# A change to a kernel

A Trainium2 kernel in raw Bass. Each change is traced through the code before it is run; then its result is given, and at the end why.

## The inputs

The reference program's inputs, by name, type and shape:

~~~text
L0_attn_x: float32 [4, 512, 128]
L0_attn_W_kv_down: float32 [128, 128]
L0_attn_W_k_up: float32 [128, 128]
L0_attn_W_v_up: float32 [128, 128]
L0_attn_W_q: float32 [128, 128]
L0_attn_W_q_rope: float32 [128, 32]
L0_attn_W_k_rope: float32 [128, 32]
L0_attn_W_o: float32 [128, 128]
L0_ffn_sW1: float32 [1, 128, 512]
L0_ffn_sb1: float32 [1, 512]
L0_ffn_sW2: float32 [1, 512, 128]
L0_ffn_sb2: float32 [1, 128]
L0_ffn_rW1: float32 [15, 128, 256]
L0_ffn_rb1: float32 [15, 256]
L0_ffn_rW2: float32 [15, 256, 128]
L0_ffn_rb2: float32 [15, 128]
L0_ffn_gW: float32 [128, 15]
L0_ffn_gb: float32 [15]
L0_c: float32 [4, 128]
L0_wmod: float32 [128, 768]
L1_attn_w_qkv: float32 [8, 16, 48]
L1_attn_w_proj: float32 [8, 16, 16]
L1_attn_b_proj: float32 [128]
L1_ffn_Wr: float32 [128, 8]
L1_ffn_br: float32 [8]
L1_ffn_ln_g: float32 [128]
L1_ffn_ln_b: float32 [128]
L1_ffn_W1: float32 [8, 128, 512]
L1_ffn_b1: float32 [8, 512]
L1_ffn_W2: float32 [8, 512, 128]
L1_ffn_b2: float32 [8, 128]
L1_c: float32 [4, 128]
L1_wmod: float32 [128, 768]
~~~

## The kernel

This version passes the check below. Parts that the changes do not touch are left out, as marked.

~~~python
from contextlib import ExitStack
import concourse.bass as bass
import numpy as np
from concourse import mybir
F32 = mybir.dt.float32
F32R = mybir.dt.float32r
BF16 = mybir.dt.bfloat16
I32 = mybir.dt.int32
ALU = mybir.AluOpType
ACT = mybir.ActivationFunctionType
AX = mybir.AxisListType
P = 128
NB, T, D = 4, 512, 128
NT = T // P
H, HD = 16, 8
DR = 32
NG, GH = 4, 4
E0, E1 = 15, 8
TOP = 3
CPR = 2 * E0 + 4
C1 = 4 * E1
SCALE0 = 1.0 / float(np.sqrt(HD + DR))
SCALE1 = float(HD) ** -0.5
MASKED = -1e30
EPS = 1e-5
C_ID = 0
C_RS = C_ID + P
C_SEL = C_RS + 64
C_TAB = C_SEL + 16
C_BASE = C_TAB + T
C_K = C_BASE + E1
C_LT = C_K + E1
C_IOTA = C_LT + E1 * E1
NBLK = T * NB // 256 + E1 - 1
C_N = C_IOTA + 16
B_MS, B_MT, B_TRI, B_ONE = 0, P, 2 * P, 3 * P
R_B0, R_B1 = 0, CPR
R_B2 = R_B1 + C1
R_LNG, R_LNB, R_BP = R_B2 + E1, R_B2 + E1 + 1, R_B2 + E1 + 2
R_C = R_BP + 1
R_N = R_C + 2 * NB
BLK = 256
CAP = T * NB // BLK
def constants():
# ... lines 45 to 57 left out
    c[64:P, C_TAB:C_TAB + T] = table
    c[:, C_BASE:C_BASE + E1] = np.arange(E1) * float(CAP * BLK)
    c[:, C_K:C_K + E1] = np.arange(E1) * float(BLK)
    e = np.arange(E1)
    c[:, C_LT:C_LT + E1 * E1] = (e[None, :] <= e[:, None]).astype(np.float32).reshape(-1)
    c[:, C_IOTA:C_IOTA + 16] = np.arange(16)
    b = c[:, C_N:]
    b[:, B_MS:B_MS + P] = np.where(p[None, :] > p[:, None], MASKED, 0)
    b[:, B_MT:B_MT + P] = np.where(p[:, None] > p[None, :], MASKED, 0)
    b[:, B_TRI:B_TRI + P] = p[:, None] < p[None, :]
    b[:, B_ONE:B_ONE + P] = 1.0
    return c
class Signal:
    def __init__(self, sem, keys):
        self.sem, self.keys, self.left = sem, list(keys), set(keys)
        self.value = {key: n + 1 for n, key in enumerate(self.keys)}
        assert len(self.value) == len(self.keys)
    def by(self, ins, key):
        self.left.remove(key)
        ins.then_inc(self.sem, 1)
        return ins
    def wait_ge(self, eng, key):
        eng.wait_ge(self.sem, self.value[key])
        if eng.engine == mybir.EngineType.SP:
            eng.nop(nofuse=True)
class Steps:
    def __init__(self, eng, sem):
        self.eng, self.sem, self.n = eng, sem, 0
    def step(self, ins):
        ins.then_inc(self.sem, 1)
        self.n += 1
        self.eng.wait_ge(self.sem, self.n)
NSU, NQ = 8 * 4 * NG, 4 * NG * NT
STAGES = 2 * NB
def s_table(L):
    at = {q: [] for q in range(-1, NQ)}
    for G in range(4 * NG):
        spread = (((-5, (0, 1, 2)), (-4, (3, 4, 5)), (-3, (6, 7))), ((-6, (0, 1)), (-5, (2, 3)), (-4, (4, 5)), (-3, (6, 7))))[L]
        for q, ns in spread:
            at[max(4 * G + q, -1)] += [8 * G + n for n in ns]
    return at
S_AT = [s_table(L) for L in range(2)]
TABLE = [{(0, "b"): ["P.ns"], (0, "d"): ["T.ot3", "P.na"], (1, "b"): ["P.n1", "P.n2"], (1, "d"): ["T.on", "P.n3"],
# ... lines 101 to 112 left out
LEAD = [["P.ns", "P.na", "P.n1", "P.n2", "P.n3", "P.ne", "P.ln1", "P.rp", "P.q", "P.rs", "P.k", "P.v"], []]
UNITS = CPR // 2
DEPTH = 3
DSTEPS = NB * UNITS + DEPTH + 3
BESIDE = {0: ["T.ot3"], 1: ["T.on"], 2: ["T.proj"], 3: ["T.ns"], 4: ["T.na"], 5: ["T.n1", "T.n2"], 6: ["T.n3"], 7: ["T.ne"],
# ... lines 118 to 123 left out
DRAIN = ["T.ot3", "T.on", "T.proj", "T.ns", "T.na", "T.n1", "T.n2", "T.n3", "T.ne", "T.ln2", "T.hs", "T.lg", "T.ha", "T.m1",
         "T.ex", "T.m2", "T.m3", "T.rt1", "T.rt2", "T.rk", "T.he"]
MISC = ["ot0", "ot1", "ot2", "ot3", "on", "proj", "ln2", "lg", "gt", "rk", "mt0", "mt1", "mt2", "mt3",
        "ln1", "rp", "rs", "q", "k", "v", "xy0", "xy1", "xy2", "xy3", "tb0", "tb1", "tb2", "tb3", "wo0", "wo1"]
def named(entry, a, to):
    kind, _, name = entry.rpartition(".")
    b = a + {"T": -1, "P": 1, "": 0}[kind]
    name = entry if name in ("ns", "na", "n1", "n2", "n3", "ne") else name
    return [(name, b)] if to[0] <= b < to[1] else []
def beside_quad(a, q, place):
    entries = TABLE[a // NB].get((q, place), [])
    first = [("wo0", 0)] if (a, q, place) == (0, 1, "d") else []
    lo = a // NB * NB
    return first + [part for entry in entries for part in named(entry, a, (lo, lo + NB))]
def beside_unit(v):
    return [part for entry in BESIDE.get(v, [])
            for part in named(entry, NB if entry[:2] == "T." else NB - 1, (NB - 1, NB + 1))]
def lead_parts(L):
    return [part for entry in LEAD[L] for part in named(entry, NB * L - 1, (0, STAGES))]
def drain_parts():
    return [part for entry in DRAIN for part in named(entry, STAGES, (0, STAGES))]
def every_part():
    out = []
    for L in range(2):
        out += lead_parts(L) + [("mt0", NB * L)]
        for a in range(NB * L, NB * L + NB):
            for q in range(4 * NG):
                out += beside_quad(a, q, "b") + beside_quad(a, q, "d")
        out += [part for v in range(DSTEPS) for part in beside_unit(v)] if L == 0 else drain_parts()
    return out
EVERY = every_part()
def order_of(*names):
    return [part for part in EVERY if part[0] in names]
def build(nc, a, out):
    ctx = ExitStack()
    with ctx:
        def sem(name):
            return ctx.enter_context(nc.semaphore(name))
        def sig(name, keys):
            return Signal(sem(name), keys)
        cursor = [16512]
        def put(name, shape, dt=F32, at=None):
            size = int(np.prod(shape[1:])) * (2 if dt == BF16 else 4)
            if at is None:
                at, cursor[0] = cursor[0], cursor[0] + (size + 63) // 64 * 64
            return nc.alloc_sbuf_tensor_at(name, shape, dt, offset=at)
        def room(size):
            at, cursor[0] = cursor[0], cursor[0] + size
            return at
        KB = 1024
        cst = put("cst", [P, C_N])
# ... lines 175 to 183 left out
        w_q = [put(f"w_q{L}", [P, P]) for L in range(2)]
        w_k1 = put("w_k1", [P, P])
        w_abs = put("w_abs", [P, 256])
        w_rope = put("w_rope", [P, P])
        w_qkv = put("w_qkv", [P, 3 * D])
# ... lines 189 to 201 left out
        hl = put("hl", [P, 4, T])
# ... lines 203 to 236 left out
        raw = put("raw", [P, 512], at=at_ring + 6 * KB)
# ... lines 238 to 249 left out
        xt = put("xt", [P, BLK], at=at_h + 12 * KB)
        at_op = room(48 * KB)
        q_op0 = put("q_op0", [P, 3 * GH, T], at=at_op)
        k_op0 = put("k_op0", [P, 3 * GH, T], at=at_op + 24 * KB)
        hid_hi = put("hid_hi", [P, 2, 2, T], at=at_op)
        hid_lo = put("hid_lo", [P, 2, 2, T], at=at_op + 8 * KB)
        q_op1 = put("q_op1", [P, 2, NG, T], at=at_op + 16 * KB)
        k_op1 = put("k_op1", [P, 2, NG, T], at=at_op + 32 * KB)
        xb = put("xb", [P, 3, 2, D], at=at_op)
        xt_hi = put("xt_hi", [P, 2, BLK], at=at_op + 3 * KB)
        xt_lo = put("xt_lo", [P, 2, BLK], at=at_op + 5 * KB)
        yt = put("yt", [P, 2, BLK], at=at_op + 7 * KB)
        yb = put("yb", [P, 2, 2, D], at=at_op + 9 * KB)
        hid1 = put("hid1", [P, 2, 4, BLK], at=at_op + 11 * KB)
# ... lines 264 to 269 left out
        pairs = [ctx.enter_context(nc.psum_tensor(f"pair{i}", [P, 2, T], F32)) for i in range(2)]
        singles = [ctx.enter_context(nc.psum_tensor(f"single{i}", [P, T], F32)) for i in range(2)]
        p_o = ctx.enter_context(nc.psum_tensor("p_o", [P, T], F32))
        p_m = ctx.enter_context(nc.psum_tensor("p_m", [P, T], F32))
        xs = nc.dram_tensor("xs", (80 * BLK, D), F32).ap()
# ... lines 275 to 277 left out
        st_full, exp_done = sig("st_full", exps), sig("exp_done", exps)
# ... lines 279 to 283 left out
        full, taken = sig("misc_full", misc), sig("misc_taken", misc)
        before = dict(zip(misc[1:], misc))
# ... lines 286 to 291 left out
        units = list(range(NB * UNITS))
# ... lines 293 to 295 left out
        g_hi, g_lo, y_step = sig("g_hi", units), sig("g_lo", units), sig("y_step", units)
# ... lines 297 to 318 left out
        PIECE0 = [(which, lo, min(lo + 8, hi)) for which in range(2) for first, hi in ((0, 2 * E0), (2 * E0, CPR)) for lo in range(first, hi, 8)]
        PIECE1 = [(which, e) for which in range(2) for e in range(0, E1, 2)]
        staged0 = [sem(f"staged0_{k}") for k in range(4)]
        staged1 = [sem(f"staged1_{k}") for k in range(2)]
        split0, split1 = sig("split0", list(range(len(PIECE0)))), sig("split1", list(range(len(PIECE1))))
        head_rows = [sem(f"head_rows{s}") for s in range(3)]
        head_rows1 = [sem(f"head_rows1_{s}") for s in range(2)]
        rope_rows = sem("rope_rows")
        m_rows = sem("m_rows")
        zeroed, scattered, stored = (sem(n) for n in ("zeroed", "scattered", "stored"))
        gathered = [sem(f"gathered{r}") for r in range(NB)]
        k_ones = sem("k_ones")
        block = ctx.enter_context(nc.Block())
        def r32(ap):
            return ap.bitcast(F32R)
        def apart(eng):
            eng.nop(nofuse=True)
        def col(L, j, r):
            return modT[:, L, j, r:r + 1]
        def x_row(r):
            return x[:, r, :, :].rearrange("p t d -> p (t d)")
        def tiles(ap):
            return ap.rearrange("p (t n) -> p t n", t=NT)
        in_units = {part for v in range(DSTEPS) for part in beside_unit(v)}
        def bank(part):
            return singles[0] if part in in_units else p_m
        acc = [p_o, p_m, p_o, p_m]
        M_ROWS, H_ROWS, H1_ROWS, R_ROWS = 32, 16 * 6, 16 * 24, 16 * 6
        TERM = [(0, 0, 1), (0, 1, 0)]
        PERM = [lambda ap: ap.rearrange("p (g j d) -> p g d j", g=NG, j=GH), lambda ap: ap.rearrange("p (g j d) -> p j d g", g=NG, j=GH)]
        PERMED = [lambda ap: ap.rearrange("p (g d j) -> p g d j", g=NG, d=HD), lambda ap: ap.rearrange("p (j d g) -> p j d g", j=GH, d=HD)]
        @block.sync
        def _(sp):
            def load(i, dst, src):
                sp.dma_start(dst, src).then_inc(loads[i], 16)
                n_load[i] += 16
            def one(ap):
                return ap.rearrange("(a d) -> a d", a=1)
            load(0, cst[:, :], a["const"][:, 0:C_N])
# ... lines 358 to 370 left out
            def expert0(n):
                which, lo, hi = PIECE0[n]
                if n >= 4:
                    split0.wait_ge(sp, n - 4)
                dst = stage0[:, n % 4, 0:hi - lo, :]
                if lo == 2 * E0:
                    src = a["L0_ffn_sW1"][0] if which == 0 else a["L0_ffn_sW2"][0].rearrange("(c p) d -> p c d", p=P)
                    dst = dst.rearrange("p c n -> p (c n)") if which == 0 else dst
                elif which == 0:
                    src = a["L0_ffn_rW1"][lo // 2:hi // 2].rearrange("e d f -> d e f")
                    dst = dst.rearrange("p (e c) n -> p e (c n)", c=2)
                else:
                    src = a["L0_ffn_rW2"][lo // 2:hi // 2].rearrange("e (c p) d -> p (e c) d", p=P)
                sp.dma_start(dst, src).then_inc(staged0[n % 4], 16)
            def expert1(n):
                which, e = PIECE1[n]
                if n >= 2:
                    split1.wait_ge(sp, n - 2)
                else:
                    y_step.wait_ge(sp, units[-1])
                dst = stage1[:, n % 2, :, :]
                if which == 0:
                    src = a["L1_ffn_W1"][e:e + 2].rearrange("e d f -> d e f")
                    dst = dst.rearrange("p (e c) n -> p e (c n)", c=4)
                else:
                    src = a["L1_ffn_W2"][e:e + 2].rearrange("e (c p) d -> p (e c) d", p=P)
                sp.dma_start(dst, src).then_inc(staged1[n % 2], 16)
            def rope_dma(r):
                taken.wait_ge(sp, ("rs", r))
                if r:
                    rope_set.wait_ge(sp, 4 * r - 2)
                for w in range(2):
                    for t in range(3):
                        sp.dma_start(qk_rope[DR * t:DR * (t + 1), w, :], rope_hl[DR * w:DR * (w + 1), TERM[w][t], :]).then_inc(rope_rows, 16)
            def head_dma(G):
                r, g, s = G // NG, G % NG, G % 3
                if G >= 3:
                    exp_done.wait_ge(sp, (0, 16 * (G - 3) + 15))
                elif G == 0:
                    sp.wait_ge(pool_set, 4)
                    apart(sp)
                for w, part in enumerate(("q", "k")):
                    taken.wait_ge(sp, (part, r))
                    for t in range(3):
                        sp.dma_start((q_op0, k_op0)[w][96 + HD * t:96 + HD * (t + 1), GH * s:GH * s + GH, :],
                                     hl[32 * g:32 * g + 32, 2 * w + TERM[w][t], :]).then_inc(head_rows[s], 16)
            def head1_dma(a_, w):
                taken.wait_ge(sp, (("q", "k")[w], a_))
                if a_ >= NB + 2:
                    exp_done.wait_ge(sp, (1, 64 * (a_ - NB - 1) - 1))
                elif w == 0:
                    sp.wait_ge(k_ones, 1)
                    apart(sp)
                for j in range(GH):
                    for t in range(3):
                        sp.dma_start((q_op1, k_op1)[w][32 * j + HD * t:32 * j + HD * (t + 1), a_ % 2, :, :],
                                     hl[32 * j:32 * j + 32, 2 * w + TERM[w][t], :]).then_inc(head_rows1[a_ % 2], 16)
            def m_dma(L, G):
                taken.wait_ge(sp, (f"mt{G % NG}", NB * L + G // NG))
                for part in range(2):
                    if L == 0:
                        dst = q_op0[96 + 24 + part:96 + 25 + part, GH * (G % 3):GH * (G % 3) + GH, :]
                    else:
                        dst = q_op1[24 + part:P:32, G // NG % 2, G % NG, :]
                    sp.dma_start(dst, mT[GH * NT * part:GH * NT * (part + 1), :]).then_inc(m_rows, 16)
            for n in range(2):
                expert0(n)
            rope_dma(0)
            for G in range(3):
                head_dma(G)
# ... lines 441 to 460 left out
            for r in range(NB):
                G = NG * r
# ... lines 463 to 477 left out
                    head_dma(G + 5)
                    m_dma(0, G + 4)
                    head_dma(G + 6)
            for n in range(10):
                sp.dma_start(xs[2048 * n:2048 * (n + 1), :].rearrange("(p b) d -> p b d", p=P),
                             zero[:, :].unsqueeze(1).broadcast_to([P, 16, D])).then_inc(zeroed, 16)
            head1_dma(NB, 0)
            head1_dma(NB, 1)
            expert1(0)
            expert1(1)
            m_dma(1, 0)
            for r in range(NB):
                G = NG * r
                m_dma(1, G + 1)
                if r == 0:
                    expert1(2)
                    expert1(3)
                if r < NB - 1:
                    head1_dma(NB + r + 1, 0)
                m_dma(1, G + 2)
                if r < NB - 1:
                    head1_dma(NB + r + 1, 1)
                if r == 0:
                    expert1(4)
                    expert1(5)
                m_dma(1, G + 3)
                if r == 0:
                    expert1(6)
                    expert1(7)
                if r < NB - 1:
                    m_dma(1, G + 4)
            blocks_of = xs.rearrange("(b p t) d -> p b (t d)", t=2, p=P)
            table_ready.wait_ge(sp, 0)
            sp.wait_ge(scattered, 16 * NB * NT)
            apart(sp)
            where = {}
            for n in range(NBLK + 3):
                if n < NBLK:
# ... lines 516 to 528 left out
        def _(pool):
            steps = Steps(pool, pool_step)
            pool.memset(w_out[1][:, :], 0.0)
            pool.memset(w_qkv[:, :], 0.0).then_inc(pool_set, 1)
            pool.wait_ge(loads[3], n_load[3])
            half = DR // 2
            pool.tensor_copy(PERMED[0](rhs_abs[:, 0:P]), PERM[0](raw[:, 2 * P:3 * P]))
            pool.tensor_copy(rhs_abs[:, 2 * P + DR:2 * P + DR + half], rhs_abs[:, 2 * P + half:2 * P + DR])
            pool.tensor_copy(rhs_abs[:, 2 * P + DR + half:2 * P + 2 * DR], rhs_abs[:, 2 * P:2 * P + half]).then_inc(pool_set, 1)
            pool.tensor_scalar(PERMED[0](w_q[0][:, :]), PERM[0](raw[:, 0:P]), SCALE0, None, ALU.mult)
            pool.tensor_copy(w_rope[:, DR:DR + half], w_rope[:, half:DR])
            pool.tensor_copy(w_rope[:, DR + half:2 * DR], w_rope[:, 0:half]).then_inc(pool_set, 1)
            pool.wait_ge(pool_set, 3)
            pool.memset(k_op0[96:P, :, :], 1.0).then_inc(pool_set, 1)
            pool.wait_ge(pool_set, 4)
            pool.memset(vaug[:, :, :, :, HD:HD + 1], 1.0)
# ... lines 545 to 552 left out
            def rope_copy(G):
                r, s = G // NG, G % 3
                pool.wait_ge(rope_rows, R_ROWS * (r + 1))
                if G >= 3:
                    exp_done.wait_ge(pool, (0, 16 * (G - 3) + 15))
                apart(pool)
                dst = slice(GH * s, GH * s + GH)
                pool.tensor_copy(r32(q_op0[0:96, dst, :]), qk_rope[:, 0:1, :].broadcast_to([96, GH, T]))
                rope_set.by(pool.tensor_copy(r32(k_op0[0:96, dst, :]), qk_rope[:, 1:2, :].broadcast_to([96, GH, T])), G)
            def weights0(n):
                which, lo, hi = PIECE0[n]
                pool.wait_ge(staged0[n % 4], 16 * (n // 4 + 1))
                src = stage0[:, n % 4, 0:hi - lo, :]
                steps.step(pool.tensor_copy(r32(w0[:, which, 0, lo:hi, :]), src))
                split0.by(pool.tensor_tensor(r32(w0[:, which, 1, lo:hi, :]), src, w0[:, which, 0, lo:hi, :], ALU.subtract), n)
            def weights1(n):
                which, e = PIECE1[n]
                pool.wait_ge(staged1[n % 2], 16 * (n // 2 + 1))
                src = stage1[:, n % 2, :, :].rearrange("p (e c) n -> p e (c n)", c=4)
                hi, lo = (w1[:, which, part, e:e + 2, :, :].rearrange("p e c n -> p e (c n)") for part in range(2))
                steps.step(pool.tensor_copy(r32(hi), src))
                split1.by(pool.tensor_tensor(r32(lo), src, hi, ALU.subtract), n)
# ... lines 575 to 578 left out
            rope_copy(4)
            for n in range(8, len(PIECE0)):
                weights0(n)
            rope_copy(5)
            rope_copy(6)
            pool.wait_ge(loads[4], n_load[4])
            pool.tensor_scalar(PERMED[1](w_q[1][:, :]), PERM[1](w_qkv[:, 0:D]), SCALE1, None, ALU.mult)
            pool.tensor_copy(PERMED[1](w_k1[:, :]), PERM[1](w_qkv[:, D:2 * D]))
            pool.wait_ge(cols_ready, 1)
            pool.tensor_copy(b_cols[:, :, 0:4], cols[:, R_B1:R_B1 + C1].rearrange("p (e c) -> p e c", c=4))
            pool.tensor_copy(b_cols[:, :, 4:5], cols[:, R_B2:R_B2 + E1].unsqueeze(2)).then_inc(pool_set, 1)
            for G in (8, 9, 10, 12, 13, 14):
                rope_copy(G)
            exp_done.wait_ge(pool, (0, GH * NQ - 1))
            pool.memset(k_op1[:, :, :, :], 1.0).then_inc(k_ones, 1)
            def add_bias(s):
                xn_ready.wait_ge(pool, ("P.ne", s))
                taken.wait_ge(pool, ("tb3", NB - 1))
                apart(pool)
                bias_added.by(pool.tensor_tensor(x[:, s - NB, :, :], x[:, s - NB, :, :],
                                                 tabs[:, 3, s - NB:s - NB + 1, :].broadcast_to([P, NT, D]), ALU.add), s)
            def modulate(s):
                xn_ready.wait_ge(pool, ("T.ne", s))
                if s > NB:
                    xn3_ready.wait_ge(pool, ("he", s - 1))
                else:
                    rope_set.wait_ge(pool, 14)
                apart(pool)
                r = s - NB
                steps.step(pool.tensor_tensor(h_tok[:, :, :], xn[:, :, :], tabs[:, 0, r:r + 1, :].broadcast_to([P, NT, D]), ALU.mult))
                htok_ready.by(pool.tensor_tensor(h_tok[:, :, :], h_tok[:, :, :], tabs[:, 1, r:r + 1, :].broadcast_to([P, NT, D]), ALU.add), s)
            def scatter(s):
                if s == NB:
                    pool.wait_ge(zeroed, 160)
                xn3_ready.wait_ge(pool, ("he", s))
                taken.wait_ge(pool, ("rk", s))
                apart(pool)
                for t in range(NT):
                    pool.indirect_dma_start(xs, bass.IndirectOffsetOnAxis(ap=idx[:, s - NB, t:t + 1], axis=0),
                                            xn3[:, t, :], None).then_inc(scattered, 16)
            for s in range(NB, STAGES):
                add_bias(s)
                if s == NB:
                    for n in range(len(PIECE1)):
                        weights1(n)
                else:
                    modulate(s - 1)
                    scatter(s - 1)
            modulate(STAGES - 1)
            scatter(STAGES - 1)
            table_ready.wait_ge(pool, 0)
            exp_done.wait_ge(pool, (1, GH * NQ - 1))
            pv_done.wait_ge(pool, (1, NQ - 1))
            apart(pool)
            w_of = w1[:, :, :, :, :, :].rearrange("p w s e c n -> p (w s) e (c n)")
# ... lines 634 to 643 left out
            for r in range(NB):
                for t in range(NT):
                    pool.indirect_dma_start(yg[:, r, t, :], None, xs, bass.IndirectOffsetOnAxis(ap=idx[:, r, t:t + 1], axis=0)).then_inc(gathered[r], 16)
        @block.scalar
        def _(act):
# ... lines 649 to 656 left out
            def take(part, ins):
                taken.by(ins, part)
            def part(name, s):
# ... lines 660 to 666 left out
                elif name == "ln1":
                    take(key, act.activation(hT[:, :], src[:, :], ACT.Identity, bias=col(L, 0, r), scale=col(L, 1, r)))
                elif name == "ln2":
                    take(key, act.activation(hF[:, :], src[:, :], ACT.Identity, bias=col(L, 3, r), scale=col(L, 4, r)))
                elif name in ("q", "k"):
                    if s > NB:
                        act.wait_ge(head_rows1[(s - 1) % 2], H1_ROWS * ((s - 1 - NB) // 2 + 1))
                    elif s:
                        for u in range(3):
                            act.wait_ge(head_rows[u], H_ROWS * len([G for G in range(4 * s) if G % 3 == u]))
                    apart(act)
                    w = ("q", "k").index(name)
                    hi_ready.by(act.activation(r32(hl[:, 2 * w, :]), src[:, :], ACT.Copy), key)
                elif name == "rs":
                    if s:
                        act.wait_ge(rope_rows, R_ROWS * s)
                        apart(act)
                    hi_ready.by(act.activation(r32(rope_hl[:, 0, :]), src[0:64, :], ACT.Copy), key)
# ... lines 685 to 693 left out
                elif name == "ex":
                    logits_ready.wait_ge(act, ("lg", s))
                    E = (E0, E1)[L]
                    rt_exp.by(act.activation(pr[:, :, 0:E], lg[:, :, 0:E], ACT.Exp), key)
                elif name == "hin":
                    taken.wait_ge(act, ("ln2", s))
                    split0.wait_ge(act, len(PIECE0) - 1)
                    apart(act)
                    h_hi_ready.by(act.activation(r32(h[:, r, 0, :]), hF[:, :], ACT.Copy), key)
# ... lines 703 to 706 left out
            def out_rows(L, G):
                pv_done.wait_ge(act, (L, NT * (G + 1) - 1))
                if G:
                    full.wait_ge(act, (f"ot{(G - 1) % NG}", NB * L + (G - 1) // NG))
                if G % NG == 0 and G:
                    full.wait_ge(act, ("proj", NB * L + G // NG - 1))
                apart(act)
                oT_ready.by(act.activation(oT[:, :], p_o[:, :], ACT.Copy), (L, G))
            def exp(L, Q, j):
                n = GH * Q + j
                lo = P * (Q % NT) if L == 0 else 0
                st_full.wait_ge(act, (L, n))
                if j == 0 and Q >= 2:
                    pv_done.wait_ge(act, (L, Q - 2))
                exp_done.by(act.activation(ring[:, n % 8, lo:T], singles[n % 2][:, lo:T], ACT.Exp), (L, n))
            def attention(s):
                L = s // NB
                for q in range(4 * NG):
                    Q = 4 * NG * (s % NB) + q
# ... lines 726 to 734 left out
            def dense():
                for v in range(DSTEPS):
# ... lines 737 to 750 left out
                    if 1 <= v <= len(units):
# ... lines 752 to 756 left out
                        if i >= 2:
                            y_step.wait_ge(act, i - 2)
                        apart(act)
                        k = 2 * (i % DEPTH)
                        g_hi.by(act.activation(r32(hid_hi[:, i % 2, :, :]), ring[:, k:k + 2, :], ACT.Copy), i)
                    done = v - DEPTH - UNITS + 1
                    if done >= 0 and done % UNITS == 0:
                        r = done // UNITS
                        y_step.wait_ge(act, UNITS * (r + 1) - 1)
                        if r:
                            full.wait_ge(act, (f"xy{r - 1}", NB - 1))
# ... lines 768 to 774 left out
                def rounded_rows(n):
                    xt_full.wait_ge(act, n)
                    if n >= 2:
                        e_full.wait_ge(act, n - 2)
                    apart(act)
                    xh_ready.by(act.activation(r32(xt_hi[:, n % 2, :]), singles[0][:, 0:BLK], ACT.Identity,
                                               bias=cols[:, R_LNB:R_LNB + 1], scale=cols[:, R_LNG:R_LNG + 1]), n)
# ... lines 782 to 796 left out
                def result(n):
                    z_full.wait_ge(act, n)
                    if n >= 2:
                        act.wait_ge(yb_out[n % 2], 16 * (n // 2))
                    apart(act)
                    yb_ready.by(act.activation(yb[:, n % 2, :, :].rearrange("p t d -> p (t d)"), singles[1][:, 0:BLK],
                                               ACT.Copy), n)
# ... lines 804 to 823 left out
        def _(pe):
            ident = cst[:, C_ID:C_ID + P]
            tri, ones = bfc[:, B_TRI:B_TRI + P], bfc[:, B_ONE:B_ONE + P]
            pe.wait_ge(loads[0], n_load[0])
            pe.transpose(p_m[:, 0:R_N], rows[:, :], cst[0:R_N, C_ID:C_ID + R_N]).then_inc(cols_full, 1)
            pe.wait_ge(loads[3], n_load[3])
            pe.transpose(singles[0][:, 0:P], raw[:, P:2 * P], ident).then_inc(kvd_full, 1)
            pe.wait_ge(silu_ready, 1)
            pe.wait_ge(loads[2], n_load[2])
# ... lines 833 to 840 left out
            def turn(dst, src):
                for t in range(NT):
                    ins = pe.transpose(dst[:, P * t:P * (t + 1)], src[:, t, :], ident)
                return ins
            def part(name, s):
# ... lines 846 to 850 left out
                if key in before:
                    taken.wait_ge(pe, before[key])
                if name[:2] == "ot":
                    oT_ready.wait_ge(pe, (L, NG * r + int(name[2])))
# ... lines 855 to 906 left out
                full.by(ins, key)
            def scores(L, dst, lhs, rhs, lhs_lo, lo, hi, diagonal, mask):
                ins = pe.matmul(dst[:, lo:hi], r32(lhs[:, lhs_lo:lhs_lo + P]), r32(rhs[:, lo:hi]), start=True, stop=L == 1)
                if L == 0:
                    ins = pe.matmul(dst[:, diagonal:diagonal + P], id_bf[:, :], bfc[:, mask:mask + P], start=False, stop=True)
                return ins
            def operands(L, G, j, K):
                if L == 0:
                    n = GH * (G % 3) + j
                    return q_op0[0:96 + K, n, :], k_op0[0:96 + K, n, :]
                return tuple(op[32 * j:32 * j + K, G // NG % 2, G % NG, :] for op in (q_op1, k_op1))
            def max_unit(L, m):
                G, p, qt = m // 8, m // 4 % 2, m % 4
                if m % 8 == 0:
                    if L == 0:
                        pe.wait_ge(head_rows[G % 3], H_ROWS * (G // 3 + 1))
                        rope_set.wait_ge(pe, G if G % NG < 3 else G - 1)
                        if G == 0:
                            pe.wait_ge(pool_set, 4)
                            pe.wait_ge(dve_set, 1)
                    elif G % NG == 0:
                        pe.wait_ge(head_rows1[G // NG % 2], H1_ROWS * (G // (2 * NG) + 1))
                if m >= 2:
                    s_taken.wait_ge(pe, (L, m - 2))
                elif L:
                    gelu_done.wait_ge(pe, units[-1])
                hi = T if L else max(2 * P, P * (qt + 1))
                for i in range(2):
                    qs, ks = operands(L, G, 2 * p + i, 24)
                    ins = scores(L, pairs[m % 2][:, i, :], qs, ks, P * qt, 0, hi, P * qt, B_MS)
                s_full.by(ins, (L, m))
            def exp_unit(L, Q, j):
                n, G, kc = GH * Q + j, Q // NT, Q % NT
                if n % 16 == 0:
                    pe.wait_ge(m_rows, M_ROWS * (4 * NG * L + G + 1))
                if n >= 2:
                    exp_done.wait_ge(pe, (L, n - 2))
                elif n == 0 and L:
                    taken.wait_ge(pe, ("xy3", NB - 1))
                elif n == 1 and L:
                    gated.wait_ge(pe, routed[-1])
# ... lines 948 to 950 left out
            def values(L, Q):
                G, kc = Q // NT, Q % NT
                exp_done.wait_ge(pe, (L, GH * Q + GH - 1))
                if Q == 0:
                    taken.wait_ge(pe, ("v", NB * L))
                    if L:
                        y_evac.wait_ge(pe, 2)
# ... lines 958 to 964 left out
            def attention(s):
                L = s // NB
                for q in range(4 * NG):
                    Q = 4 * NG * (s % NB) + q
                    waiting = list(S_AT[L][Q])
                    for j in range(GH):
                        exp_unit(L, Q, j)
# ... lines 972 to 982 left out
            def lead(L):
                for name, b in lead_parts(L):
                    part(name, b)
                for i, m in enumerate(S_AT[L][-1]):
                    max_unit(L, m)
                    if i == 8:
                        part("mt0", NB * L)
            def dense():
# ... lines 991 to 1004 left out
                def spread_gate(v):
                    r, e = v // UNITS, v % UNITS
                    at = slice(32 * r, 32 * r + 32)
                    if e == 0:
                        taken.wait_ge(pe, ("gt", r))
                        exp_done.wait_ge(pe, (0, GH * NQ - 1))
                    if v:
                        gated.wait_ge(pe, routed[routed.index(v) - 1])
                    spread.by(pe.matmul(singles[1][:, :], r32(sel[at, e:e + 1].broadcast_to([32, P])), r32(gateT[at, :]), start=True, stop=True), v)
                def second(v):
                    r, u = v // UNITS, v % UNITS
                    dst = acc[r]
                    if u == 0:
                        if r == 0:
                            oT_ready.wait_ge(pe, (0, 4 * NG - 1))
                        elif r == 1:
                            taken.wait_ge(pe, ("ot2", NB - 1))
                        else:
                            y_evac.wait_ge(pe, r - 2)
# ... lines 1024 to 1033 left out
                    y_step.by(ins, v)
                split0.wait_ge(pe, len(PIECE0) - 1)
                for v in range(DSTEPS):
                    if v < len(units):
# ... lines 1038 to 1046 left out
            def expert_blocks():
                def rows_in(n):
                    pe.wait_ge(xb_in[n % 3], 16 * (n // 3 + 1))
                    if n == 0:
                        exp_done.wait_ge(pe, (1, GH * NQ - 1))
                    if n >= 1:
                        xl_ready.wait_ge(pe, n - 1)
                    for t in range(2):
                        lo = P * t
                        ins = pe.transpose(singles[0][:, lo:lo + P], xb[:, n % 3, t, :], ident)
                    xt_full.by(ins, n)
# ... lines 1058 to 1071 left out
                def second_layer(n):
                    e_lo.wait_ge(pe, n)
                    if n >= 2:
                        yt_ready.wait_ge(pe, n - 2)
                    dst = (p_o, p_m)[n % 2][:, 0:BLK]
                    for c in range(4):
                        hi, lo = (r32(wst[:, n % 2, 2 + half, P * c:P * (c + 1)]) for half in range(2))
                        pe.matmul(dst, hi, r32(hid1_hi[:, n % 2, c, :]), start=(c == 0), stop=False)
                        pe.matmul(dst, hi, r32(hid1_lo[:, n % 2, c, :]), start=False, stop=False)
                        ins = pe.matmul(dst, lo, r32(hid1_hi[:, n % 2, c, :]), start=False, stop=(c == 3))
                    y_full.by(ins, n)
                def rows_out(n):
                    yt_ready.wait_ge(pe, n)
                    if n >= 1:
                        yb_ready.wait_ge(pe, n - 1)
                    for t in range(2):
                        lo = P * t
                        ins = pe.transpose(singles[1][:, lo:lo + P], yt[:, n % 2, P * t:P * (t + 1)], ident)
                    z_full.by(ins, n)
                oT_ready.wait_ge(pe, (1, 4 * NG - 1))
                taken.wait_ge(pe, misc[-1])
                rows_in(0)
                for n in range(NBLK + 2):
# ... lines 1095 to 1113 left out
        def _(dve):
# ... lines 1115 to 1121 left out
            dve.wait_ge(cols_ready, 1)
            dve.tensor_tensor(silu[:, 0, :], silu[:, 1, :], cols[:, R_C:R_C + 2 * NB], ALU.mult).then_inc(silu_ready, 1)
            def norm_stats(k, src):
                apart(dve)
                for t in range(NT):
                    ins = dve.bn_stats(stats[k][:, t, :], src[:, t, :])
                step(ins)
            def norm_seed(k):
                apart(dve)
                for t in range(NT):
                    ins = dve.bn_aggr(mv[k][:, t, :], stats[k][:, t, :])
                step(ins)
                v, y = nwt[k][:, 0, :], nwt[k][:, 1, :]
                step(dve.tensor_scalar(v, mv[k][:, :, 1], EPS, None, ALU.add))
                step(dve.tensor_scalar(y.bitcast(I32), v.bitcast(I32), -0.5, float(0x5F3759DF), ALU.mult, ALU.add))
            def newton(k):
                v, y, z = nwt[k][:, 0, :], nwt[k][:, 1, :], nwt[k][:, 2, :]
                step(dve.scalar_tensor_tensor(out=z, in0=y, scalar=-0.5, in1=y, op0=ALU.mult, op1=ALU.mult))
                step(dve.tensor_tensor(z, z, v, ALU.mult))
                step(dve.scalar_tensor_tensor(out=y, in0=z, scalar=1.5, in1=y, op0=ALU.add, op1=ALU.mult))
            def norm_end(k, src, dst):
                for t in range(NT):
                    ins = dve.tensor_scalar(dst[:, t, :], src[:, t, :], mv[k][:, t, 0:1], nwt[k][:, 1, t:t + 1], ALU.subtract, ALU.mult)
                return ins
            def modulation():
                dve.wait_ge(mod_full, 1)
                step(dve.tensor_copy(modT[:, :, :, :].rearrange("p l j b -> p (l j b)"), p_o[:, 0:12 * NB]))
                dve.memset(p_o[:, :], 0.0)
                gg = modT[:, :, 2:6:3, :]
                step(dve.tensor_scalar(guard[:, :, :, :], gg, 0.0, 2.0, ALU.is_ge, ALU.mult))
                step(dve.scalar_tensor_tensor(out=gg, in0=gg, scalar=-1.0, in1=gg, op0=ALU.mult, op1=ALU.max))
                step(dve.tensor_scalar(gg, gg, 0.25, None, ALU.max))
                step(dve.scalar_tensor_tensor(out=gg, in0=guard[:, :, :, :], scalar=-1.0, in1=gg, op0=ALU.add, op1=ALU.mult))
                dve.tensor_scalar(bpga[:, :], modT[:, 1, 2, :], cols[:, R_BP:R_BP + 1], None, ALU.mult)
                dve.tensor_scalar(modT[:, :, 1, :], modT[:, :, 1, :], 1.0, None, ALU.add)
                dve.tensor_scalar(modT[:, :, 4, :], modT[:, :, 4, :], 1.0, None, ALU.add).then_inc(mod_ready, 1)
            def take(key, ins):
                taken.by(ins, key)
            def part(name, s):
# ... lines 1161 to 1169 left out
                def wide(ap):
                    return ap.unsqueeze(2).broadcast_to([P, NT, E])
# ... lines 1172 to 1208 left out
                elif name in ("wo0", "wo1"):
                    dve.wait_ge(loads[4], n_load[4])
                    L = int(name[2])
# ... lines 1212 to 1289 left out
            def max_unit(L, m):
                G, p, qt = m // 8, m // 4 % 2, m % 4
                s_full.wait_ge(dve, (L, m))
                hi = T if L else P * (qt + 1)
                s_taken.by(dve.tensor_reduce(mneg[:, G % 2, qt, 2 * p:2 * p + 2], pairs[m % 2][:, :, 0:hi],
                                             axis=AX.X, op=ALU.max, negate=True), (L, m))
                if m % 8 == 7:
                    s_taken.wait_ge(dve, (L, m))
                    n = G - 1
                    if n >= 0:
                        full.wait_ge(dve, (f"mt{n % NG}", NB * L + n // NG))
                        apart(dve)
                    turned = mneg[:, G % 2, :, :].rearrange("p q j -> p j q")
                    step(dve.tensor_copy(r32(mrow[:, 0, :, :]), turned))
                    m_split.by(dve.tensor_tensor(r32(mrow[:, 1, :, :]), turned, mrow[:, 0, :, :], ALU.subtract), (L, G))
# ... lines 1305 to 1326 left out
            def attention(s):
                L = s // NB
                for q in range(4 * NG):
                    waiting = S_AT[L][4 * NG * (s % NB) + q]
                    for m in waiting[0:1]:
                        max_unit(L, m)
                    for name, b in beside_quad(s, q, "b"):
                        part(name, b)
                    for m in waiting[1:]:
                        max_unit(L, m)
                    for name, b in beside_quad(s, q, "d"):
                        part(name, b)
# ... lines 1339 to 1353 left out
            def block_table():
                N = NBLK
# ... lines 1356 to 1376 left out
                def low_rows(n):
                    xh_ready.wait_ge(dve, n)
                    if n >= 2:
                        e_full.wait_ge(dve, n - 2)
                    apart(dve)
                    step(dve.tensor_scalar(xt[:, :], singles[0][:, 0:BLK], cols[:, R_LNG:R_LNG + 1],
                                           cols[:, R_LNB:R_LNB + 1], ALU.mult, ALU.add))
                    xl_ready.by(dve.tensor_tensor(r32(xt_lo[:, n % 2, :]), xt[:, :], xt_hi[:, n % 2, :], ALU.subtract), n)
                def low_hidden(n):
                    e_hi.wait_ge(dve, n)
                    if n >= 2:
                        y_full.wait_ge(dve, n - 2)
                    apart(dve)
                    e_lo.by(dve.tensor_tensor(r32(hid1_lo[:, n % 2, :, :]), hid1[:, n % 2, :, :], hid1_hi[:, n % 2, :, :], ALU.subtract), n)
                def result(n):
                    y_full.wait_ge(dve, n)
                    if n >= 2:
                        z_full.wait_ge(dve, n - 2)
                    apart(dve)
                    yt_ready.by(dve.tensor_scalar(yt[:, n % 2, :], (p_o, p_m)[n % 2][:, 0:BLK], b_blk[:, n % 2, 4:5], None, ALU.add), n)
# ... lines 1397 to 1427 left out
_INS = ['L0_attn_x', 'L0_attn_W_kv_down', 'L0_attn_W_k_up', 'L0_attn_W_v_up', 'L0_attn_W_q', 'L0_attn_W_q_rope',
# ... lines 1429 to 1432 left out
def kernel(**inputs):
# ... lines 1434 to 1437 left out
    for name in _INS:
        arrays[f"in_{name}_dram"] = v = np.ascontiguousarray(inputs[name])
        args[name] = nc.dram_tensor(f"in_{name}_dram", v.shape, mybir.dt.from_np(v.dtype), kind="ExternalInput").ap()
    arrays["const_dram"] = c = constants()
    args["const"] = nc.dram_tensor("const_dram", c.shape, F32, kind="ExternalInput").ap()
    out = nc.dram_tensor("out_dram", (NB, T, D), F32, kind="ExternalOutput").ap()
# ... lines 1444 to 1447 left out
~~~

## The check

Each version is built for the chip and then run in the instruction-level simulator with its race detector on. The run must end, and the outputs must be finite and agree with the reference within bounds. A version can fail by a data race, a semaphore race, a deadlock, NaN or inf, wrong values, a read of memory that it has not written, or a refusal by the build. The simulator fills memory that was never written with NaN and refuses most reads of bytes that still belong to an earlier tile.

## Change 1, to the kernel above

~~~diff
--- before.py
+++ after.py
@@ -31,8 +31,9 @@
 C_K = C_BASE + E1
 C_LT = C_K + E1
 C_IOTA = C_LT + E1 * E1
+C_HM = C_IOTA + 16
 NBLK = T * NB // 256 + E1 - 1
-C_N = C_IOTA + 16
+C_N = C_HM + GH
 B_MS, B_MT, B_TRI, B_ONE = 0, P, 2 * P, 3 * P
 R_B0, R_B1 = 0, CPR
 R_B2 = R_B1 + C1
@@ -61,6 +62,8 @@
     e = np.arange(E1)
     c[:, C_LT:C_LT + E1 * E1] = (e[None, :] <= e[:, None]).astype(np.float32).reshape(-1)
     c[:, C_IOTA:C_IOTA + 16] = np.arange(16)
+    for j in range(GH):
+        c[:, C_HM + j] = ((p < 96) & (p % GH == j)) | (p == 96 + j) | (p == 96 + GH + j)
     b = c[:, C_N:]
     b[:, B_MS:B_MS + P] = np.where(p[None, :] > p[:, None], MASKED, 0)
     b[:, B_MT:B_MT + P] = np.where(p[:, None] > p[None, :], MASKED, 0)
@@ -253,8 +256,9 @@
         k_op0 = put("k_op0", [P, 3 * GH, T], at=at_op + 24 * KB)
         hid_hi = put("hid_hi", [P, 2, 2, T], at=at_op)
         hid_lo = put("hid_lo", [P, 2, 2, T], at=at_op + 8 * KB)
-        q_op1 = put("q_op1", [P, 2, NG, T], at=at_op + 16 * KB)
-        k_op1 = put("k_op1", [P, 2, NG, T], at=at_op + 32 * KB)
+        k_op1 = put("k_op1", [P, 4 * GH, T], at=at_op)
+        q_op1 = put("q_op1", [P, NG, T], at=at_op + 32 * KB)
+        k_stk = put("k_stk", [P, NG, T], at=at_op + 40 * KB)
         xb = put("xb", [P, 3, 2, D], at=at_op)
         xt_hi = put("xt_hi", [P, 2, BLK], at=at_op + 3 * KB)
         xt_lo = put("xt_lo", [P, 2, BLK], at=at_op + 5 * KB)
@@ -322,7 +326,8 @@
         staged1 = [sem(f"staged1_{k}") for k in range(2)]
         split0, split1 = sig("split0", list(range(len(PIECE0)))), sig("split1", list(range(len(PIECE1))))
         head_rows = [sem(f"head_rows{s}") for s in range(3)]
-        head_rows1 = [sem(f"head_rows1_{s}") for s in range(2)]
+        head_rows1 = [sem(f"head_rows1_{g}") for g in range(NG)]
+        k_masked = sig("k_masked", list(range(4 * NG)))
         rope_rows = sem("rope_rows")
         m_rows = sem("m_rows")
         zeroed, scattered, stored = (sem(n) for n in ("zeroed", "scattered", "stored"))
@@ -343,10 +348,12 @@
         def bank(part):
             return singles[0] if part in in_units else p_m
         acc = [p_o, p_m, p_o, p_m]
-        M_ROWS, H_ROWS, H1_ROWS, R_ROWS = 32, 16 * 6, 16 * 24, 16 * 6
+        M_ROWS, H_ROWS, R_ROWS = 32, 16 * 6, 16 * 6
         TERM = [(0, 0, 1), (0, 1, 0)]
-        PERM = [lambda ap: ap.rearrange("p (g j d) -> p g d j", g=NG, j=GH), lambda ap: ap.rearrange("p (g j d) -> p j d g", g=NG, j=GH)]
-        PERMED = [lambda ap: ap.rearrange("p (g d j) -> p g d j", g=NG, d=HD), lambda ap: ap.rearrange("p (j d g) -> p j d g", j=GH, d=HD)]
+        def by_head(ap):
+            return ap.rearrange("p (g j d) -> p g d j", g=NG, j=GH)
+        def by_dim(ap):
+            return ap.rearrange("p (g d j) -> p g d j", g=NG, d=HD)
         @block.sync
         def _(sp):
             def load(i, dst, src):
@@ -414,24 +421,25 @@
                     for t in range(3):
                         sp.dma_start((q_op0, k_op0)[w][96 + HD * t:96 + HD * (t + 1), GH * s:GH * s + GH, :],
                                      hl[32 * g:32 * g + 32, 2 * w + TERM[w][t], :]).then_inc(head_rows[s], 16)
-            def head1_dma(a_, w):
-                taken.wait_ge(sp, (("q", "k")[w], a_))
-                if a_ >= NB + 2:
-                    exp_done.wait_ge(sp, (1, 64 * (a_ - NB - 1) - 1))
-                elif w == 0:
+            def head1_dma(G):
+                r, g = G // NG, G % NG
+                if G >= NG:
+                    exp_done.wait_ge(sp, (1, 16 * (G - NG) + 15))
+                elif G == 0:
                     sp.wait_ge(k_ones, 1)
                     apart(sp)
-                for j in range(GH):
+                for w, part in enumerate(("q", "k")):
+                    taken.wait_ge(sp, (part, NB + r))
                     for t in range(3):
-                        sp.dma_start((q_op1, k_op1)[w][32 * j + HD * t:32 * j + HD * (t + 1), a_ % 2, :, :],
-                                     hl[32 * j:32 * j + 32, 2 * w + TERM[w][t], :]).then_inc(head_rows1[a_ % 2], 16)
+                        sp.dma_start((q_op1, k_stk)[w][32 * t:32 * (t + 1), g, :],
+                                     hl[32 * g:32 * g + 32, 2 * w + TERM[w][t], :]).then_inc(head_rows1[g], 16)
             def m_dma(L, G):
                 taken.wait_ge(sp, (f"mt{G % NG}", NB * L + G // NG))
                 for part in range(2):
                     if L == 0:
                         dst = q_op0[96 + 24 + part:96 + 25 + part, GH * (G % 3):GH * (G % 3) + GH, :]
                     else:
-                        dst = q_op1[24 + part:P:32, G // NG % 2, G % NG, :]
+                        dst = q_op1[96 + GH * part:96 + GH * (part + 1), G % NG, :]
                     sp.dma_start(dst, mT[GH * NT * part:GH * NT * (part + 1), :]).then_inc(m_rows, 16)
             for n in range(2):
                 expert0(n)
@@ -481,8 +489,8 @@
             for n in range(10):
                 sp.dma_start(xs[2048 * n:2048 * (n + 1), :].rearrange("(p b) d -> p b d", p=P),
                              zero[:, :].unsqueeze(1).broadcast_to([P, 16, D])).then_inc(zeroed, 16)
-            head1_dma(NB, 0)
-            head1_dma(NB, 1)
+            for g in range(NG):
+                head1_dma(g)
             expert1(0)
             expert1(1)
             m_dma(1, 0)
@@ -492,11 +500,9 @@
                 if r == 0:
                     expert1(2)
                     expert1(3)
-                if r < NB - 1:
-                    head1_dma(NB + r + 1, 0)
                 m_dma(1, G + 2)
                 if r < NB - 1:
-                    head1_dma(NB + r + 1, 1)
+                    head1_dma(G + 4)
                 if r == 0:
                     expert1(4)
                     expert1(5)
@@ -505,7 +511,10 @@
                     expert1(6)
                     expert1(7)
                 if r < NB - 1:
+                    head1_dma(G + 5)
                     m_dma(1, G + 4)
+                    head1_dma(G + 6)
+                    head1_dma(G + 7)
             blocks_of = xs.rearrange("(b p t) d -> p b (t d)", t=2, p=P)
             table_ready.wait_ge(sp, 0)
             sp.wait_ge(scattered, 16 * NB * NT)
@@ -532,10 +541,10 @@
             pool.memset(w_qkv[:, :], 0.0).then_inc(pool_set, 1)
             pool.wait_ge(loads[3], n_load[3])
             half = DR // 2
-            pool.tensor_copy(PERMED[0](rhs_abs[:, 0:P]), PERM[0](raw[:, 2 * P:3 * P]))
+            pool.tensor_copy(by_dim(rhs_abs[:, 0:P]), by_head(raw[:, 2 * P:3 * P]))
             pool.tensor_copy(rhs_abs[:, 2 * P + DR:2 * P + DR + half], rhs_abs[:, 2 * P + half:2 * P + DR])
             pool.tensor_copy(rhs_abs[:, 2 * P + DR + half:2 * P + 2 * DR], rhs_abs[:, 2 * P:2 * P + half]).then_inc(pool_set, 1)
-            pool.tensor_scalar(PERMED[0](w_q[0][:, :]), PERM[0](raw[:, 0:P]), SCALE0, None, ALU.mult)
+            pool.tensor_scalar(by_dim(w_q[0][:, :]), by_head(raw[:, 0:P]), SCALE0, None, ALU.mult)
             pool.tensor_copy(w_rope[:, DR:DR + half], w_rope[:, half:DR])
             pool.tensor_copy(w_rope[:, DR + half:2 * DR], w_rope[:, 0:half]).then_inc(pool_set, 1)
             pool.wait_ge(pool_set, 3)
@@ -582,15 +591,16 @@
             rope_copy(5)
             rope_copy(6)
             pool.wait_ge(loads[4], n_load[4])
-            pool.tensor_scalar(PERMED[1](w_q[1][:, :]), PERM[1](w_qkv[:, 0:D]), SCALE1, None, ALU.mult)
-            pool.tensor_copy(PERMED[1](w_k1[:, :]), PERM[1](w_qkv[:, D:2 * D]))
+            pool.tensor_scalar(by_dim(w_q[1][:, :]), by_head(w_qkv[:, 0:D]), SCALE1, None, ALU.mult)
+            pool.tensor_copy(by_dim(w_k1[:, :]), by_head(w_qkv[:, D:2 * D]))
             pool.wait_ge(cols_ready, 1)
             pool.tensor_copy(b_cols[:, :, 0:4], cols[:, R_B1:R_B1 + C1].rearrange("p (e c) -> p e c", c=4))
             pool.tensor_copy(b_cols[:, :, 4:5], cols[:, R_B2:R_B2 + E1].unsqueeze(2)).then_inc(pool_set, 1)
             for G in (8, 9, 10, 12, 13, 14):
                 rope_copy(G)
             exp_done.wait_ge(pool, (0, GH * NQ - 1))
-            pool.memset(k_op1[:, :, :, :], 1.0).then_inc(k_ones, 1)
+            pool.memset(k_stk[96:P, :, :], 1.0).then_inc(k_ones, 1)
+            pool.wait_ge(k_ones, 1)
             def add_bias(s):
                 xn_ready.wait_ge(pool, ("P.ne", s))
                 taken.wait_ge(pool, ("tb3", NB - 1))
@@ -616,14 +626,43 @@
                 for t in range(NT):
                     pool.indirect_dma_start(xs, bass.IndirectOffsetOnAxis(ap=idx[:, s - NB, t:t + 1], axis=0),
                                             xn3[:, t, :], None).then_inc(scattered, 16)
+            def mask(G):
+                g = G % NG
+                pool.wait_ge(head_rows1[g], H_ROWS * (G // NG + 1))
+                if G >= 4:
+                    exp_done.wait_ge(pool, (1, 16 * (G - 4) + 15))
+                elif G == 2:
+                    y_step.wait_ge(pool, units[-1])
+                apart(pool)
+                for j in range(GH):
+                    ins = pool.tensor_scalar(r32(k_op1[0:104, GH * ((G + 2) % 4) + j, :]), k_stk[0:104, g, :],
+                                             cst[0:104, C_HM + j:C_HM + j + 1], None, ALU.mult)
+                k_masked.by(ins, G)
+            for G in range(3):
+                mask(G)
             for s in range(NB, STAGES):
+                G = NG * (s - NB)
                 add_bias(s)
+                mask(G + 3)
                 if s == NB:
-                    for n in range(len(PIECE1)):
+                    for n in range(0, 4):
                         weights1(n)
                 else:
                     modulate(s - 1)
+                if s < STAGES - 1:
+                    mask(G + 4)
+                if s == NB:
+                    for n in range(4, 6):
+                        weights1(n)
+                if s < STAGES - 1:
+                    mask(G + 5)
+                if s == NB:
+                    for n in range(6, len(PIECE1)):
+                        weights1(n)
+                else:
                     scatter(s - 1)
+                if s < STAGES - 1:
+                    mask(G + 6)
             modulate(STAGES - 1)
             scatter(STAGES - 1)
             table_ready.wait_ge(pool, 0)
@@ -670,7 +709,8 @@
                     take(key, act.activation(hF[:, :], src[:, :], ACT.Identity, bias=col(L, 3, r), scale=col(L, 4, r)))
                 elif name in ("q", "k"):
                     if s > NB:
-                        act.wait_ge(head_rows1[(s - 1) % 2], H1_ROWS * ((s - 1 - NB) // 2 + 1))
+                        for g in range(NG):
+                            act.wait_ge(head_rows1[g], H_ROWS * (s - NB))
                     elif s:
                         for u in range(3):
                             act.wait_ge(head_rows[u], H_ROWS * len([G for G in range(4 * s) if G % 3 == u]))
@@ -914,7 +954,8 @@
                 if L == 0:
                     n = GH * (G % 3) + j
                     return q_op0[0:96 + K, n, :], k_op0[0:96 + K, n, :]
-                return tuple(op[32 * j:32 * j + K, G // NG % 2, G % NG, :] for op in (q_op1, k_op1))
+                rows_in = 96 if K == 24 else 104
+                return q_op1[0:rows_in, G % NG, :], k_op1[0:rows_in, GH * ((G + 2) % 4) + j, :]
             def max_unit(L, m):
                 G, p, qt = m // 8, m // 4 % 2, m % 4
                 if m % 8 == 0:
@@ -924,8 +965,8 @@
                         if G == 0:
                             pe.wait_ge(pool_set, 4)
                             pe.wait_ge(dve_set, 1)
-                    elif G % NG == 0:
-                        pe.wait_ge(head_rows1[G // NG % 2], H1_ROWS * (G // (2 * NG) + 1))
+                    else:
+                        k_masked.wait_ge(pe, G)
                 if m >= 2:
                     s_taken.wait_ge(pe, (L, m - 2))
                 elif L:
~~~

### Trace

1. The diff, in order.
- Constants: `C_HM`, GH = 4 columns, `C_N` 816 → 820; `constants()` fills the mask.
- SBUF: `k_op1` [128,16,512] at at_op+0; `q_op1` [128,4,512] at +32 KB; new `k_stk` at +40 KB.
- Semaphores: `head_rows1` one per g (4), new `k_masked` with 16 keys; `H1_ROWS` gone.
- `PERM`/`PERMED` become `by_head`/`by_dim`.
- SP: `head1_dma(G)` per group, `m_dma` rows 96..103, new issue order.
- Pool: layer-1 weights reordered, `k_stk` ones, `mask(G)` woven among `add_bias`, `weights1`, `modulate`, `scatter`.
- ACT: q/k waits. PE: `operands`, and the wait in `max_unit`.

2. Arithmetic. `by_dim` places head j of group g, dim d, in row 32g+4d+j. `head1_dma` copies `hl[32*g:32*g+32, ...]` to rows 32t..32t+31, so p % 4 == j picks head j in all three terms. The mask zeroes other heads in K, and the unmasked Q meets zeros there. `m_dma` puts 16×128 = 2048 elements of `mT` into four rows of 512: row 96+j is the high part of head j, 100+j the low. The mask keeps exactly those two, multiplied by the ones of `k_stk[96:P]`. K == 24 reads rows 0..95; otherwise 104. The caller's K in `exp_unit` is left out. Head 4g+j is the same grouping as under the old permutation. Values hold.

3. Space and aliases. `k_op1` is 16·512·4 = 32 KB, `q_op1` 8 KB, `k_stk` 8 KB: 48 KB, the room reserved. `cst` goes from 3264 to 3280 bytes, padded 3328; 64 bytes of growth, total not formable. Slots are (G+2)%4: G=0 at 16 KB, G=1 at 24 KB, G=2 at 0 (over `hid_hi`), G=3 at 8 KB (over `hid_lo`). Do G=2 and 3 overwrite dense operands? `elif G == 2: y_step.wait_ge(pool, units[-1])` precedes both, and PE's last `y_step` follows its hid reads. G=0, 1, `k_stk` and `q_op1` lie over `q_op0`/`k_op0`; Pool's `exp_done` (0, last) wait and SP's `k_ones` wait stand between. Closed.

4. Who writes what is read. `k_stk` rows 96..103: memset, followed by `pool.wait_ge(k_ones, 1)`. Rows 0..95: six DMAs per group of 16 = 96 = `H_ROWS`; `mask(G)` waits for 96·(G//4+1), which also covers the q rows. PE then waits for `k_masked` G, so q rows reach it transitively. `q_op1` rows 96..103 are read only in `exp_unit`, after `m_rows`. `cst` columns: Pool has waited for `cols_ready`, whose chain begins at PE's `loads[0]` wait (the writer of `cols_ready` is left out; `head_rows1` depends on PE anyway). No unwritten byte.

5. Pool operands. `tensor_scalar` reads 104 partitions from 0 with a [104,1] scalar, SBUF only; the Trainium skill bars only PSUM from this engine. Output is bitcast to F32R, and 0/1 factors keep rounded values exact. Four instructions, one increment on the last: does it cover the first three? The GPSIMD page says each core takes its own 16 partitions; the queue is FIFO per core, and completion needs all eight cores. The four have no mutual dependency. Closed.

6. Reuse. `mask(4)` writes slot 2 again after `exp_done` (1,15); exp units are the last PE readers of group 0, and PE matmuls complete in program order. `mask(15)` waits for (1,191), the end of group 11, same slot. `head1_dma(4)` overwrites `q_op1[:,0]` and `k_stk[:,0]` after the same (1,15), which follows `mask(0)` through `k_masked`. `m_dma(1,4)` comes after `head1_dma(4)` on SP, so row 96's old reader is gone.

7. Semaphore race on `head_rows1`? ACT at s=5 waits for 96 on all four, at s=6 for 192. `head1_dma(4)` issues three q copies once q of 5 is taken, possibly before ACT's k wait of 96. That value was already reached at ACT's own q wait, so later increments cannot satisfy it early. With k first, the q copies still lie after both. For Pool, the next round on one g needs `exp_done` of the previous group, which follows Pool's wait. Closed by ordering.

8. Deadlock, first trips. Pool: masks 0,1,2, `add_bias(4)`, mask 3, pieces 0–3, mask 4, pieces 4,5, mask 5, pieces 6,7, mask 6. SP: head1 0–3, pieces 0,1, m 0, m 1, pieces 2,3 (need splits 0,1), m 2, head1 4, pieces 4,5 (splits 2,3), m 3, pieces 6,7 (splits 4,5), head1 5, m 4, head1 6, 7. Does mask 5 precede something SP needs for head1 5? Splits 4 and 5 come before mask 5. Mask 4 needs head1 4, issued after piece 3 only. No cycle. `add_bias(4)` needs `P.ne` 4, a dense-side part.

9. Against PE. Group G's max starts at Q = 4G−6: G=4 at 10, G=5 at 14, G=7 at 22, G=8 at 26. Mask 7 needs group 3's exps (Q 15) and head1 7, after m 4 (max 4 ends at Q 13). Fine. ACT's q for s=6 needs head1 7, and sits in stage 5, after Q 15. Mask 8 follows `modulate(4)`, needing `T.ne` 4 before stage 5's q=10; that table row is left out. The printed drain order has twelve parts after `T.ne` within the stage, consistent with an early place. Mask 9 (q=14) is before `scatter(4)`. Mask 10, after `scatter(4)`, is needed at Q 34, stage 6 q=2, while `T.rk` 4 belongs to stage 5. Last: mask 14 after `scatter(5)`, needed at Q 50, stage 7 q=2; mask 15 needed at Q 54 after `add_bias(7)`, whose `P.ne` is in stage 6. All sixteen masks appear in order.

10. Tail. `xb` now covers `k_op1` slot 0. SP waits for all scatters; `scatter(7)` waits for `rk` 7, which lies in the drain after PE's last attention. Ordered. Lines 264 to 269 may place more buffers there; not guessed.

11. Weighing: no fault follows from the printed lines. The riskiest access is masks 2 and 3 over the dense hidden buffers, closed by the `y_step` wait. The remaining doubt is the hidden place of `T.ne` before mask 8. The forecast is a pass.

Verdict before the run: it passes the check (chance of passing: 81 in 100).

### Result

The version passed the check. It also gave the right result on a Trainium2 chip.

## Why change 1 passed

A near version deadlocked:

~~~text
DeadlockException: Deadlock detected!
simulate(): machine quiescent with 9 timeline(s) still parked — deadlock:
  Core 0: PL waits for SP, SP waits for PL.
  Core 0: PL is stuck at I-1294 (EventSemaphore, just before kernel.py:638): head_rows1_1 (Sem179) is 96 and must be >= 192. SP I-639 (DMACopy, kernel.py:434) would add 16, but comes 6 instructions after I-630, where SP is stuck; 17 more instructions would add to it.
  Core 0: SP is stuck at I-630 (EventSemaphore, just before kernel.py:404): split1 (Sem174) is 4 and must be >= 5. PL I-1302 (TensorTensor, kernel.py:583) would add 1, but comes 6 instructions after I-1294, where PL is stuck; 3 more instructions would add to it.
[cut]
~~~

From that version to this one:

~~~diff
--- before.py
+++ after.py
@@ -652,7 +652,11 @@
                 if s < STAGES - 1:
                     mask(G + 4)
+                if s == NB:
+                    for n in range(4, 6):
+                        weights1(n)
+                if s < STAGES - 1:
                     mask(G + 5)
                 if s == NB:
-                    for n in range(4, len(PIECE1)):
+                    for n in range(6, len(PIECE1)):
                         weights1(n)
                 else:
~~~

The place most easily broken is the issue order between SP and Pool in the first layer-1 stage. The rule comes from the code, and the near run's message confirms it: a blocked queue issues nothing behind its wait, so Pool must split pieces 4 and 5 before it waits in `mask(5)`.

On SP, `expert1(6)` and `expert1(7)` stand before `head1_dma(5)`. `expert1(6)` runs `split1.wait_ge(sp, n - 2)`, key 4, value 5; `expert1(7)` needs value 6. `mask(5)` waits on `head_rows1[1]` for 96·(5//4+1) = 192, which needs the six copies of `head1_dma(5)`.

The near version ran `mask(G + 5)` before `for n in range(4, len(PIECE1))`. Its message matches: Pool is stuck at I-1294 with `head_rows1_1` at 96 of 192, and SP at I-630 with `split1` at 4 of 5. Each queue's missing increment lies 6 instructions past the other's block.

Here `for n in range(4, 6)` stands ahead of `mask(G + 5)`. Pieces 4 and 5 can be staged, because `expert1(4)` and `expert1(5)` need only splits 2 and 3. They raise `split1` to 6, SP passes both waits, and `head1_dma(5)` is issued. The version passed in the simulator and separately gave the right result on the chip.

The trace in hindsight. Step 8 decided it: it lists SP's order, asks "Does mask 5 precede something SP needs for head1 5?" and closes it with "Splits 4 and 5 come before mask 5". The near run hung on exactly that pair.

The recounts agree: 3264 to 3280 bytes, 96 rows per group, (1,191) for mask 15, maxima at Q 26, 34, 50 and 54.

Step 11 names the hidden-buffer overlap as riskiest, although the printed deadlock lay in step 8's order. Steps 2, 3, 4, 8, 9 and 10 rest partly on left-out lines: the caller's K, `second`, the writer of `cols_ready`, the place of `P.ne`, the `T.ne` row and the tail. For this run, the pass settles the doubt about `T.ne` before mask 8.

To carry over. When a change weaves new waits into two queues that already feed each other through a small staging ring, list both queues in issue order and check that every increment one queue needs comes before the other's wait on something issued later.
